# A change to a kernel

A Trainium2 kernel in raw Bass. Each change is traced through the code before it is run; then its result is given, and at the end why.

## The inputs

From the reference program:

~~~python
kernel_name = 'mk_adaln_d1_jaxref_r8_f73b33'
_drawn_inputs = setup_inputs
def setup_inputs(seed: int=0):
    np.random.seed(seed)
    _w = jnp.asarray
    def _L0_attn_setup():
        import jax, jax.numpy as jnp
        import numpy as np
        HEADS = 16
        DIM_HEAD = 128
        SCALE = 16.0
        EPS = 1e-05
        def _layernorm(x, g):
            mu = jnp.mean(x, axis=-1, keepdims=True)
            var = jnp.mean((x - mu) ** 2, axis=-1, keepdims=True)
            return (x - mu) * jax.lax.rsqrt(var + EPS) * g
        def _l2norm(t):
            return t * jax.lax.rsqrt(jnp.sum(t * t, axis=-1, keepdims=True) + 1e-12)
        key = jax.random.key(seed)
        ks = jax.random.split(key, 5)
        B, N, dim = (2, 256, 256)
        hidden = HEADS * DIM_HEAD
        x = jax.random.normal(ks[0], (B, N, dim), dtype=jnp.float32)
        g_norm = jnp.ones((dim,), dtype=jnp.float32)
        Wq = jax.random.normal(ks[1], (dim, hidden), dtype=jnp.float32) * dim ** (-0.5)
        Wkv = jax.random.normal(ks[2], (dim, 2 * DIM_HEAD), dtype=jnp.float32) * dim ** (-0.5)
        Wout = jax.random.normal(ks[3], (hidden, dim), dtype=jnp.float32) * hidden ** (-0.5)
        g_out = jnp.ones((dim,), dtype=jnp.float32)
        return {'x': x, 'g_norm': g_norm, 'Wq': Wq, 'Wkv': Wkv, 'Wout': Wout, 'g_out': g_out}
    _L0_attn_in = _L0_attn_setup()
    def _L0_ffn_setup():
        import jax, jax.numpy as jnp
        import numpy as np
        DIM = 256
        N_EXPERTS = 8
        TOP_K = 2
        key = jax.random.key(seed)
        ks = jax.random.split(key, 5)
        x = jax.random.normal(ks[0], (4, 512, DIM), dtype=jnp.float32)
        W_up = jax.random.normal(ks[1], (DIM, DIM), dtype=jnp.float32) * (1.0 / np.sqrt(DIM))
        W_down = jax.random.normal(ks[2], (DIM, DIM), dtype=jnp.float32) * (1.0 / np.sqrt(DIM))
        W_gate = jax.random.normal(ks[3], (N_EXPERTS, DIM), dtype=jnp.float32) * (1.0 / np.sqrt(DIM))
        W_expert = jax.random.normal(ks[4], (DIM, DIM), dtype=jnp.float32) * (1.0 / np.sqrt(DIM))
        return {'x': x, 'W_up': W_up, 'W_down': W_down, 'W_gate': W_gate, 'W_expert': W_expert}
    _L0_ffn_in = _L0_ffn_setup()
    _L0_c = _w((lambda *s: np.random.randn(*s).astype(np.float32) * 0.05)(16, 256))
    _L0_wmod = _w((lambda *s: np.random.randn(*s).astype(np.float32) * 0.05)(256, 6 * 256) * 256 ** (-0.5))
    _d = {'L0_attn_x': _L0_attn_in['x'], 'L0_attn_g_norm': _L0_attn_in['g_norm'], 'L0_attn_Wq': _L0_attn_in['Wq'], 'L0_attn_Wkv': _L0_attn_in['Wkv'], 'L0_attn_Wout': _L0_attn_in['Wout'], 'L0_attn_g_out': _L0_attn_in['g_out'], 'L0_ffn_W_up': _L0_ffn_in['W_up'], 'L0_ffn_W_down': _L0_ffn_in['W_down'], 'L0_ffn_W_gate': _L0_ffn_in['W_gate'], 'L0_ffn_W_expert': _L0_ffn_in['W_expert'], 'L0_c': _L0_c, 'L0_wmod': _L0_wmod}
    _x0 = _d['L0_attn_x']
    _d['L0_attn_x'] = jax.random.normal(jax.random.fold_in(jax.random.key(seed), 1), (16, 256, 256), dtype=_x0.dtype)
    del _x0
    return _d
def setup_inputs(seed=0):
    import zlib
    import numpy as np
    out = dict(_drawn_inputs(seed))
    spreads = {'L0_attn_g_norm': (1.0, 0.2), 'L0_attn_g_out': (1.0, 0.2)}
    factors = {}
    for name, (base, spread) in spreads.items():
        noise = np.random.default_rng([zlib.crc32(name.encode()), seed]).standard_normal(out[name].shape)
        drawn = base * np.exp(spread * noise) if base else spread * noise
        out[name] = jnp.asarray(drawn.astype(out[name].dtype))
    for name, factor in factors.items():
        out[name] = (out[name] * factor).astype(out[name].dtype)
    return out
~~~

## The kernel

This version passes the check below. Parts that the changes do not touch are left out, as marked.

~~~python
from contextlib import ExitStack
import concourse.bass as bass
from concourse import mybir
F32 = mybir.dt.float32
F32R = mybir.dt.float32r
ALU = mybir.AluOpType
ACT = mybir.ActivationFunctionType
B, N, D = 16, 256, 256
HEADS, DH = 16, 128
P = 128
DC = D // P
PAIRS = B // 2
TOK = 2 * N
KT = N // P
TILES = TOK // P
EXPERTS = 8
EG = D + EXPERTS
# ... lines 18 to 21 left out
NEWTON = 4
P_LN1 = 3 * TILES + NEWTON
# ... lines 24 to 28 left out
E_MOD = 8
MOD_FIX = 13
GATE = 4 + 5
def adaln_block(nc, x, g_norm_pc, wq, wkv, wo, g_out, wup_t, wdown_t, wgate_t, wexp, c_t, wmod, scratch, out):
    x_v = x.rearrange("(u b) (j p) d -> u p b j d", b=2, p=P)
    out_v = out.rearrange("(u b) (j p) d -> u p b j d", b=2, p=P)
    mod_v = scratch.rearrange("(u b) k d -> u b k d", b=2)
    with ExitStack() as ctx:
# ... lines 37 to 40 left out
        def sem(name):
            return ctx.enter_context(nc.semaphore(name))
        ps_q = psum("ps_q", [P, TOK])
        ps_s = psum("ps_s", [P, TOK])
        ps_sim = psum("ps_sim", [P, KT, TOK])
        ps_o = psum("ps_o", [P, TOK])
        ps_out = psum("ps_out", [P, TILES, D])
        ps_x = psum("ps_x", [P, TOK])
        wq_h, wq_l = sb("wq_h", [P, DC, HEADS * DH], F32R), sb("wq_l", [P, DC, HEADS * DH], F32R)
        wo_h, wo_l = sb("wo_h", [P, HEADS, D], F32R), sb("wo_l", [P, HEADS, D], F32R)
        wkv_h, wkv_l = sb("wkv_h", [P, DC, 2 * DH], F32R), sb("wkv_l", [P, DC, 2 * DH], F32R)
        wup_h, wup_l = sb("wup_h", [P, DC, D], F32R), sb("wup_l", [P, DC, D], F32R)
        wdn_h, wdn_l = sb("wdn_h", [P, DC, D], F32R), sb("wdn_l", [P, DC, D], F32R)
        weg_h, weg_l = sb("weg_h", [P, DC, EG], F32R), sb("weg_l", [P, DC, EG], F32R)
        ones = sb("ones", [P, P], F32R)
        ident = sb("ident", [P, P])
        gn = sb("gn", [P, DC])
        xn_h, xn_l = sb("xn_h", [P, DC, TOK], F32R), sb("xn_l", [P, DC, TOK], F32R)
        xc_h, xc_l = sb("xc_h", [P, DC, TOK], F32R), sb("xc_l", [P, DC, TOK], F32R)
        k_h, k_l = sb("k_h", [P, TOK], F32R), sb("k_l", [P, TOK], F32R)
        v_h, v_l = sb("v_h", [P, TILES, DH], F32R), sb("v_l", [P, TILES, DH], F32R)
        xin = sb("xin", [P, 2, KT, D])
        xin_flat = xin[:, :, :, :].rearrange("p b j d -> p (b j d)")
        ksq, kn = xin_flat[:, 0:TOK], xin_flat[:, TOK:2 * TOK]
        kr, vt = ksq, ksq
        ksq_h, ksq_l = sb("ksq_h", [P, TOK], F32R), sb("ksq_l", [P, TOK], F32R)
        mod_a = sb("mod_a", [P, 2, 2, D])
        late = sb("late", [P, 2, 2048])
        mod_b = late[:, 0, :].rearrange("p (b k d) -> p b k d", b=2, k=4)
        xres = late[:, 1, 0:1024].rearrange("p (b j d) -> p b j d", b=2, j=KT)
        ox = late[:, 1, 1024:2048].rearrange("p (b j d) -> p b j d", b=2, j=KT)
        ht_h, ht_l = sb("ht_h", [P, DC, TOK], F32R), sb("ht_l", [P, DC, TOK], F32R)
        rt_h, rt_l = sb("rt_h", [P, DC, TOK], F32R), sb("rt_l", [P, DC, TOK], F32R)
        ex = sb("ex", [P, TILES, EG])
# ... lines 75 to 82 left out
        ss = sb("ss", [P, TOK])
        ss_h, ss_l = sb("ss_h", [P, TOK], F32R), sb("ss_l", [P, TOK], F32R)
        o_work = sb("o_work", [P, 2, TOK])
        rden, on = o_work[:, 0, :], o_work[:, 1, :]
# ... lines 87 to 92 left out
        g_s, g_i, g_w = sb("g_s", [P, TILES]), sb("g_i", [P, TILES]), sb("g_w", [P, TILES])
        c_sb, c_e, c_s = sb("c_sb", [P, DC, B]), sb("c_e", [P, DC, B]), sb("c_s", [P, DC, B])
        gout16 = sq[0:B, 0:D]
        mod_rows = (pr[0:B, :, :].rearrange("b c (k d) -> b (c k) d", d=D),
                    q_work[0:B, 0, :].rearrange("b (k d) -> b k d", d=D))
        c_in, gn_in, gout_in = sem("c_in"), sem("gn_in"), sem("gout_in")
        wmod_in = [sem(f"wmod_in{n}") for n in range(3)]
# ... lines 100 to 106 stand in the diff
        w2_hi, w2_lo = sem("w2_hi"), sem("w2_lo")
        c_exp, c_chain, mod_mm, mod_fix = sem("c_exp"), sem("c_chain"), sem("mod_mm"), sem("mod_fix")
        p_ln, p_mod, p_rs = sem("p_ln"), sem("p_mod"), sem("p_rs")
        xt_tr, xnh_done, xnl_done = sem("xt_tr"), sem("xnh_done"), sem("xnl_done")
        xch_done, xcl_done = sem("xch_done"), sem("xcl_done")
        kproj_done, ksq_done, ksqh_done, ksql_done = sem("kproj_done"), sem("ksq_done"), sem("ksqh_done"), sem("ksql_done")
        ksum_done, kln_done, rk_done, kn_done, kh_done, kl_done = sem("ksum_done"), sem("kln_done"), sem("rk_done"), sem("kn_done"), sem("kh_done"), sem("kl_done")
        vproj_done, vt_done, vtr_done, vh_done, vl_done = sem("vproj_done"), sem("vt_done"), sem("vtr_done"), sem("vh_done"), sem("vl_done")
        qproj_done, sq_done, sqh_done, sql_done = sem("qproj_done"), sem("sq_done"), sem("sqh_done"), sem("sql_done")
        qsum_done, qln_done, rq_done, qn_done, qh_done, ql_done = sem("qsum_done"), sem("qln_done"), sem("rq_done"), sem("qn_done"), sem("qh_done"), sem("ql_done")
        sim_done, exp_done, ph_done, pl_done = sem("sim_done"), sem("exp_done"), sem("ph_done"), sem("pl_done")
        ss_done, ssh_done, ssl_done, den_done = sem("ss_done"), sem("ssh_done"), sem("ssl_done"), sem("den_done")
        av_done, dln_done, rden_done, on_done, oh_done, ol_done = sem("av_done"), sem("dln_done"), sem("rden_done"), sem("on_done"), sem("oh_done"), sem("ol_done")
        out_done = sem("out_done")
        oxa_done, oxd_done, e_ln, e_mod, e_rs = sem("oxa_done"), sem("oxd_done"), sem("e_ln"), sem("e_mod"), sem("e_rs")
# ... lines 122 to 128 stand in the diff
            eng.wait_ge(s, value)
        class Step:
            def __init__(self, t, t16, h, first, last, past=False):
                self.t, self.t16, self.h, self.first, self.last, self.past = t, t16, h, first, last, past
            def n(self, d, per=1, k=None):
                k = per if k is None else k
# ... lines 135 to 140 left out
        def run(eng, step):
            for h in range(HEADS):
                step(Step(0, 0, h, True, False))
            with eng.Fori(1, PAIRS - 1) as t:
                t16 = t * HEADS
                for h in range(HEADS):
                    step(Step(t, t16, h, False, False))
            for h in range(HEADS):
# ... lines 149 to 154 stand in the diff
            def load_x(u):
                sp.wait_ge(kl_done, u)
                sp.wait_ge(vtr_done, u)
                sp.dma_start(xin[:, :, :, :], x_v[u]).then_inc(xin_in, 16)
                sp.dma_start(mod_a[:, :, :, :], mod_v[u, :, 0:2, :].partition_broadcast(P)).then_inc(moda_in, 16)
            def load_late(w):
                after(sp, e_mod, w * E_MOD)
                sp.dma_start(mod_b, mod_v[w, :, 2:6, :].partition_broadcast(P)).then_inc(modb_in, 16)
                sp.dma_start(xres, x_v[w]).then_inc(xres_in, 16)
            def store(w):
                sp.wait_ge(e_mod, w * E_MOD + E_MOD)
                sp.dma_start(out_v[w], ox).then_inc(out_stored, 16)
# ... lines 167 to 169 left out
            for n, place in enumerate((pr, q_work, o_work)):
                sp.dma_start(place[:, :, :], wmod_v[:, :, n * 512:(n + 1) * 512]).then_inc(wmod_in[n], 16)
            sp.dma_start(gout16, g_out.partition_broadcast(B)).then_inc(gout_in, 16)
            sp.dma_start(gn[:, :], g_norm_pc).then_inc(gn_in, 16)
            sp.dma_start(ss[:, :].rearrange("p (c n) -> p c n", c=DC),
                         wkv.rearrange("(c p) n -> p c n", p=P)).then_inc(wkv_in, 16)
            wq_v = wq.rearrange("(c p) n -> c p n", p=P)
# ... lines 177 to 197 stand in the diff
                load_late(t - 1)
                load_x(t + 1)
# ... lines 200 to 208 stand in the diff
                pe.matmul(o, wh, mh, start=start, stop=False, **kw)
                pe.matmul(o, wh, ml, start=False, stop=False, **kw)
                return pe.matmul(o, wl, mh, start=False, stop=stop, **kw)
            def project(o, wh, wl, cols, xh, xl):
                for c in range(DC):
                    last = mm3(o, wh[:, c, cols], wl[:, c, cols], xh[:, c, :], xl[:, c, :], c == 0, c == DC - 1)
                return last
# ... lines 216 to 218 left out
            def scores(s):
# ... lines 220 to 222 left out
                for c in range(KT):
                    after(pe, exp_done, s.n(-1, KT, c + 1))
                    for b in range(2):
                        kt = slice((b * KT + c) * P, (b * KT + c + 1) * P)
                        tok = slice(b * N, (b + 1) * N)
                        last = mm3(ps_sim[:, c, tok], k_h[:, kt], k_l[:, kt], q_h[:, tok], q_l[:, tok], True, True)
# ... lines 229 to 235 left out
            def attend(s):
# ... lines 237 to 241 left out
                for b in range(2):
                    tok = slice(b * N, (b + 1) * N)
                    for c in range(KT):
                        i = b * KT + c
                        last = mm3(ps_o[:, tok], v_h[:, i, :], v_l[:, i, :], pr_h[:, par, c, tok], pr_l[:, par, c, tok],
                                   c == 0, c == KT - 1)
                last.then_inc(av_done, 1)
            def softmax_sums(s):
                pe.wait_ge(ssl_done, s.n(-1))
                if s.has(1):
                    pe.wait_ge(qln_done, s.n(1))
                column_sums(ss_h[:, :], ss_l[:, :]).then_inc(den_done, 1)
# ... lines 254 to 260 left out
            def out_project(s):
                pe.wait_ge(ol_done, s.n(-2))
                if s.h == 2:
                    after(pe, oxa_done, s.t)
                    after(pe, oxd_done, s.t)
                    if s.first:
                        pe.wait_ge(w_lo, 4)
                h = (s.h - 2) % HEADS
                for j in range(TILES):
                    tile = slice(j * P, (j + 1) * P)
                    last = mm3(ps_out[:, j, :], o_h[:, tile], o_l[:, tile], wo_h[:, h, :], wo_l[:, h, :],
                               h == 0 and j % 2 == 0, h == HEADS - 1, skip_group_check=True)
                last.then_inc(out_done, 1)
# ... lines 274 to 287 stand in the diff
                project(ps_x[:, :], wkv_h, wkv_l, slice(0, DH), xn_h, xn_l).then_inc(kproj_done, 1)
            def k_norm(u, s):
                pe.wait_ge(ksql_done, u + 1)
                if s is not None:
# ... lines 292 to 335 stand in the diff
                else:
                    pe.wait_ge(f_done, w * TILES + KT)
# ... lines 338 to 344 stand in the diff
                h, t = s.h, s.t
                if not s.first:
# ... lines 347 to 398 left out
            for n, (place, bank) in enumerate(((pr, ps_sim[:, 0, :]), (q_work, ps_sim[:, 1, :]), (o_work, ps_o[:, :]))):
                pe.wait_ge(wmod_in[n], 16)
                for c in range(DC):
                    last = pe.matmul(bank[0:B, :], c_s[:, c, :], place[:, c, :], start=(c == 0), stop=(c == DC - 1))
                last.then_inc(mod_mm, 1)
            pe.wait_ge(const_done, 1)
            for c in range(DC):
# ... lines 406 to 426 stand in the diff
            h_transpose(w, 1)
            up(w, 0)
# ... lines 429 to 431 left out
            shared(w, 0, True)
            shared(w, 1, True)
        @block.scalar
        def _(act):
            def copy(o, i, **kw):
                return act.activation(o, i, ACT.Copy, **kw)
# ... lines 438 to 454 left out
            def q_rsqrt(s):
                act.wait_ge(qsum_done, s.n(1))
                after(act, qn_done, s.n(0))
                rsqrt(rq, ps_s[:, :], eps_q, qln_done, rq_done, s.n(1))
# ... lines 459 to 466 left out
            def squares(s):
                act.wait_ge(qproj_done, s.n(1))
                after(act, sql_done, s.n(0))
                act.activation(sq[:, :], ps_q[:, :], ACT.Square).then_inc(sq_done, 1)
                after(act, qsum_done, s.n(0))
                act.activation(sq_h[:, :], ps_q[:, :], ACT.Square).then_inc(sqh_done, 1)
            def xn_hi(u, c):
                act.wait_ge(xt_tr, u * DC + c + 1)
# ... lines 475 to 481 stand in the diff
                act.wait_ge(xnh_done, u * DC + DC)
                copy(xc_h[:, :, :], xn_h[:, :, :].bitcast(F32)).then_inc(xch_done, 1)
            def k_squares(u):
                act.wait_ge(kproj_done, u + 1)
                act.activation(ksq, ps_x[:, :], ACT.Square).then_inc(ksq_done, 1)
                act.activation(ksq_h[:, :], ps_x[:, :], ACT.Square).then_inc(ksqh_done, 1)
# ... lines 488 to 497 left out
            def p_rsqrt(u, k):
                ln_rsqrt(ln_p, p_ln, u * P_LN + (k * P_LN1 + 2 * TILES), p_rs, u * 4 + 2 * k)
            def e_rsqrt(w, k):
                ln_rsqrt(ln_e, e_ln, w * E_LN + (k * E_LN1 + 2 * TILES), e_rs, w * 4 + 2 * k)
            def k_hi(u, s):
                act.wait_ge(kn_done, u + 1)
                if s is not None:
                    act.wait_ge(sim_done, s.n(0, KT))
# ... lines 506 to 518 stand in the diff
                copy(ox[:, 0, :, :], ps_out[:, 0:KT, :]).then_inc(oxa_done, 1)
            def h_hi(w, c):
# ... lines 521 to 537 stand in the diff
            def guesses(s):
                h, t = s.h, s.t
                if not s.last:
# ... lines 541 to 589 left out
            def step(s):
# ... lines 591 to 597 left out
                if s.has(1):
                    q_rsqrt(s)
                guesses(s)
                if s.h == 14 and not s.last:
                    x_move(s.t + 1, s)
                consume_a(s)
                ss_hi(s)
# ... lines 605 to 610 stand in the diff
            act.wait_ge(eps_done, 3)
            p_rsqrt(0, 0)
            act.wait_ge(wkv_in, 16)
            copy(wkv_h[:, :, :], ss[:, :].rearrange("p (c n) -> p c n", c=DC)).then_inc(wkv_hi, 1)
            act.wait_ge(stage_in[0], 16)
            copy(wq_h[:, 0, :], late[:, 0, :]).then_inc(w_hi, 1)
            act.wait_ge(stage_in[1], 16)
            copy(wq_h[:, 1, :], late[:, 1, :]).then_inc(w_hi, 1)
            p_rsqrt(0, 1)
            act.wait_ge(gn_in, 16)
            xn_hi(0, 0)
# ... lines 622 to 637 stand in the diff
            o_hi(END[1])
            take_out(PAIRS - 1, END[1])
            e_rsqrt(PAIRS - 1, 0)
            e_rsqrt(PAIRS - 1, 1)
            for c in range(DC):
                h_hi(PAIRS - 1, c)
# ... lines 644 to 649 left out
        def _(dve):
            def sub(o, a, b):
                return dve.tensor_tensor(o, a, b, ALU.subtract)
# ... lines 653 to 683 left out
            def sq_lo(s):
                dve.wait_ge(sqh_done, s.n(1))
                sub(sq_l[:, :], sq[:, :], sq_h[:, :].bitcast(F32)).then_inc(sql_done, 1)
# ... lines 687 to 702 left out
            def first_stats(u, i):
                if i == 0:
                    dve.wait_ge(xin_in, u * 16 + 16)
                ln_stats(xin, i, ln_p, p_ln)
            def first_means(u):
                ln_means(ln_p, p_ln, u * P_LN)
            def first_newton(u):
                newton(ln_p, p_ln, u * P_LN + 2 * TILES, p_rs, u * 4 + 2)
            def p_apply(u, i):
# ... lines 712 to 718 stand in the diff
                ln_means(ln_p, p_ln, u * P_LN + P_LN1)
            def second_newton(u):
# ... lines 721 to 727 stand in the diff
                    dve.wait_ge(qproj_done, s.n(1))
                dve.wait_ge(xnl_done, u * DC + DC)
                dve.tensor_copy(xc_l[:, :, :], xn_l[:, :, :].bitcast(F32)).then_inc(xcl_done, 1)
            def k_norms(u):
                dve.wait_ge(rk_done, u + 1)
                dve.tensor_tensor(kn, ps_x[:, :], kr, ALU.mult).then_inc(kn_done, 1)
            def k_lo(u):
                dve.wait_ge(kh_done, u + 1)
# ... lines 736 to 742 stand in the diff
                after(dve, out_stored, w * 16)
                dve.tensor_copy(ox[:, 1, :, :], ps_out[:, KT:2 * KT, :]).then_inc(oxd_done, 1)
            def third_stats(w, i):
                if i % KT == 0:
                    dve.wait_ge(oxd_done if i else oxa_done, w + 1)
                ln_stats(ox, i, ln_e, e_ln)
# ... lines 749 to 774 left out
            def fourth_apply(w):
                for j in range(KT):
                    normal_tile(ox[:, 1, j, :], xres[:, 1, j, :], ln_e, KT + j).then_inc(e_ln, 1)
            def fourth_scale(w, j):
                scale_tile(ox[:, 0, j, :], xres[:, 0, j, :], ln_e, j, mod_b[:, 0, 2, :]).then_inc(e_ln, 1)
            def fourth_shift(w):
                dve.wait_ge(e_ln, w * E_LN + E_LN1 + E_READY + KT)
                for j in range(KT):
# ... lines 783 to 792 stand in the diff
                dve.memset(g_w[:, :], 0.0)
                for j in range(TILES):
                    dve.max(top[:, j, :], ex[:, j, D:EG]).then_inc(gate, 1)
                dve.wait_ge(gate, w * GATE + 4)
                dve.tensor_tensor(g_d[:, :, :], top[:, :, 0:2], top[:, :, 0:1].to_broadcast([P, TILES, 2]),
                                  ALU.subtract).then_inc(gate, 1)
            def gate_weight(w):
# ... lines 800 to 804 left out
                dve.tensor_tensor(g_r[:, :, :], g_e[:, :, :], g_i[:, :].unsqueeze(2).to_broadcast([P, TILES, 2]),
                                  ALU.mult).then_inc(gate, 1)
                dve.wait_ge(gate, w * GATE + 8)
                dve.tensor_tensor(g_w[:, :], g_r[:, :, 0], g_r[:, :, 1], ALU.add).then_inc(gate, 1)
            def combine(w, b):
                dve.wait_ge(shared_done, w * 2 + b + 1)
                if b == 0:
# ... lines 812 to 818 stand in the diff
                if not s.last:
                    if at == (1, 3):
# ... lines 821 to 926 left out
            def step(s):
# ... lines 928 to 938 left out
                    q_lo(s)
# ... lines 940 to 945 stand in the diff
            dve.memset(fones, ONE).then_inc(ones_done, 1)
# ... lines 947 to 949 left out
            dve.tensor_scalar(c_e[:, :, :], c_e[:, :, :], 1.0, None, ALU.add).then_inc(c_chain, 1)
# ... lines 951 to 953 left out
            dve.tensor_tensor(c_s[:, :, :], c_sb[:, :, :], c_s[:, :, :], ALU.mult).then_inc(c_chain, 1)
            for i in range(TILES):
                first_stats(0, i)
            first_means(0)
# ... lines 958 to 1011 stand in the diff
            take_out(w, END[1])
# ... lines 1013 to 1031 left out
                relu_lo(w, m_)
            gate_top(w)
# ... lines 1034 to 1039 stand in the diff
                return pool.tensor_tensor(o, a, b, op)
            def rows(m):
                return m.unsqueeze(1).to_broadcast([P, KT, D])
            def p_sum(s):
                pool.wait_ge(exp_done, s.n(0, KT))
                after(pool, ssl_done, s.n(-1))
                tt(ss[:, :], pr[:, 0, :], pr[:, 1, :], ALU.add).then_inc(ss_done, 1)
# ... lines 1047 to 1052 left out
            def modulate_in(u, b, k):
                if k == 0:
                    pool.wait_ge(p_ln, u * P_LN + (P_LN1 - TILES + (b + 1) * KT))
                    pool.wait_ge(moda_in, u * 16 + 16)
                    tt(xin[:, b, :, :], xin[:, b, :, :], rows(mod_a[:, b, 1, :]), ALU.mult).then_inc(p_mod, 1)
                else:
                    pool.wait_ge(p_mod, u * P_MOD + (2 * b + 1))
                    tt(xin[:, b, :, :], xin[:, b, :, :], rows(mod_a[:, b, 0, :]), ALU.add).then_inc(p_mod, 1)
            def ksq_lo(u):
                pool.wait_ge(ksqh_done, u + 1)
                tt(ksq_l[:, :], ksq, ksq_h[:, :].bitcast(F32), ALU.subtract).then_inc(ksql_done, 1)
# ... lines 1064 to 1079 left out
            def finish(w, b, k):
                if k == 0:
                    pool.wait_ge(f_done, w * TILES + (b + 1) * KT)
                    tt(ox[:, b, :, :], ox[:, b, :, :], rows(mod_b[:, b, 3, :]), ALU.mult).then_inc(e_mod, 1)
                else:
                    pool.wait_ge(e_mod, w * E_MOD + (4 + 2 * b + 1))
                    tt(ox[:, b, :, :], ox[:, b, :, :], xres[:, b, :, :], ALU.add).then_inc(e_mod, 1)
# ... lines 1087 to 1110 left out
                between(s, 1)
            pool.memset(ident[:, :], 0.0).then_inc(const_zero, 1)
# ... lines 1113 to 1125 stand in the diff
                src = stage2[:, 0:DC * n].rearrange("p (c n) -> p c n", c=DC)
                pool.wait_ge(w2_in, 32 + 16 * i)
# ... lines 1128 to 1135 stand in the diff
            w = PAIRS - 1
            for k in range(2):
# ... lines 1138 to 1146 stand in the diff
    import concourse.bacc as bacc
    from concourse.bass_utils import run_bass_kernel_spmd
    nc = bacc.Bacc("TRN2", target_bir_lowering=False, num_devices=1)
    arrays = {
        "x": L0_attn_x, "g_norm_pc": np.transpose(np.reshape(L0_attn_g_norm, (DC, P))), "wq": L0_attn_Wq, "wkv": L0_attn_Wkv, "wo": L0_attn_Wout,
        "g_out": L0_attn_g_out, "wup_t": np.transpose(L0_ffn_W_up), "wdown_t": np.transpose(L0_ffn_W_down),
# ... lines 1153 to 1157 left out
    scratch = nc.dram_tensor("modulation", (B, 6, D), F32, kind="Internal").ap()
# ... lines 1159 to 1162 left out
~~~

## The check

Each version is built for the chip and then run in the instruction-level simulator with its race detector on. The run must end, and the outputs must be finite and agree with the reference within bounds. A version can fail by a data race, a semaphore race, a deadlock, NaN or inf, wrong values, a read of memory that it has not written, or a refusal by the build. The simulator fills memory that was never written with NaN and refuses most reads of bytes that still belong to an earlier tile.

## Change 1, to the kernel above

~~~diff
--- before.py
+++ after.py
@@ -100,7 +100,7 @@
         wkv_in, w2_in = sem("wkv_in"), sem("w2_in")
         stage_in = [sem("stage_in0"), sem("stage_in1")]
         xin_in, moda_in, xres_in, modb_in = sem("xin_in"), sem("moda_in"), sem("xres_in"), sem("modb_in")
-        out_stored, mod_stored = sem("out_stored"), sem("mod_stored")
+        out_stored, moda_stored, modb_stored = sem("out_stored"), sem("moda_stored"), sem("modb_stored")
         const_zero, const_done, ones_done, eps_done = sem("const_zero"), sem("const_done"), sem("ones_done"), sem("eps_done")
         w_hi, w_lo = sem("w_hi"), sem("w_lo")
         wkv_hi, wkv_lo = sem("wkv_hi"), sem("wkv_lo")
@@ -122,7 +122,8 @@
         h_tr, hh_done, hl_done = sem("h_tr"), sem("hh_done"), sem("hl_done")
         up_done, rh_done, rl_done = sem("up_done"), sem("rh_done"), sem("rl_done")
         xg_done, ex_done, gate, gate_exp = sem("xg_done"), sem("ex_done"), sem("gate"), sem("gate_exp")
-        shared_done, f_done = sem("shared_done"), sem("f_done")
+        shared_done, f_done, tail_done = sem("shared_done"), sem("f_done"), sem("tail_done")
+        start_mod = sem("start_mod")
         def after(eng, s, value):
             if isinstance(value, int) and value <= 0:
                 return
@@ -149,6 +150,24 @@
                 step(Step(PAIRS - 1, (PAIRS - 1) * HEADS, h, False, True))
         END = [Step(PAIRS, PAIRS * HEADS, h, False, True, past=True) for h in range(2)]
         START = [Step(0, 0, h, False, False) for h in (-2, -1)]
+        def start(u):
+            return isinstance(u, int) and u == 0
+        def final(w):
+            return isinstance(w, int) and w == PAIRS - 1
+        def xt_bank(u, c):
+            return ps_q[:, :] if start(u) and c == 1 else ps_x[:, :]
+        def v_bank(u):
+            return ps_out[:, 0:KT, :].rearrange("p j d -> p (j d)") if start(u) else ps_x[:, :]
+        def vtr_bank(u):
+            return ps_out[:, KT:TILES, :].rearrange("p j d -> p (j d)") if start(u) else ps_x[:, :]
+        def vt_place(u):
+            return on if start(u) else vt
+        def ht_bank(w, c):
+            return (ps_q, ps_s)[c][:, :] if final(w) else ps_x[:, :]
+        def pair_bank(w, i):
+            return ps_sim[:, i, :] if final(w) else ps_x[:, :]
+        def ex_bank(w, j):
+            return ((ps_q, ps_s, ps_o, ps_x)[j] if final(w) else ps_x)[:, 0:EG]
         block = ctx.enter_context(nc.Block())
         @block.sync
         def _(sp):
@@ -177,21 +196,27 @@
             wo_v = wo.rearrange("(g h p) n -> g p h n", g=2, p=P)
             for i in range(2):
                 sp.dma_start(late[:, i, :], wq_v[i]).then_inc(stage_in[i], 16)
-            sp.wait_ge(mod_stored, 32)
-            sp.dma_start(mod_a[:, :, :, :], mod_v[0, :, 0:2, :].partition_broadcast(P)).then_inc(moda_in, 16)
-            for i in range(2):
-                sp.wait_ge(w_lo, i + 1)
-                sp.dma_start(late[:, i, :].rearrange("p (h n) -> p h n", n=D), wo_v[i]).then_inc(stage_in[i], 16)
             stage2 = ex[:, :, :].rearrange("p j n -> p (j n)")
-            for i, w in enumerate((None, wup_t, wdown_t)):
+            def load_w2(i, w):
                 after(sp, w2_lo, i)
-                if w is None:
+                if i == 0:
                     place = stage2[:, 0:DC * EG].rearrange("p (c n) -> p c n", c=DC)
-                    sp.dma_start(place[:, :, 0:D], wexp.rearrange("(c p) n -> p c n", p=P)).then_inc(w2_in, 16)
+                    sp.dma_start(place[:, :, 0:D], w.rearrange("(c p) n -> p c n", p=P)).then_inc(w2_in, 16)
                     sp.dma_start(place[:, :, D:EG], wgate_t.rearrange("(c p) n -> p c n", p=P)).then_inc(w2_in, 16)
                 else:
                     sp.dma_start(stage2[:, 0:DC * D].rearrange("p (c n) -> p c n", c=DC),
                                  w.rearrange("(c p) n -> p c n", p=P)).then_inc(w2_in, 16)
+            def load_wo(i):
+                sp.wait_ge(w_lo, i + 1)
+                sp.dma_start(late[:, i, :].rearrange("p (h n) -> p h n", n=D), wo_v[i]).then_inc(stage_in[i], 16)
+            load_w2(0, wexp)
+            sp.wait_ge(moda_stored, 16)
+            sp.dma_start(mod_a[:, :, :, :], mod_v[0, :, 0:2, :].partition_broadcast(P)).then_inc(moda_in, 16)
+            load_w2(1, wup_t)
+            load_wo(0)
+            load_w2(2, wdown_t)
+            load_wo(1)
+            sp.wait_ge(modb_stored, 32)
             load_x(1)
             sp.wait_ge(w_lo, 4)
             with sp.Fori(1, PAIRS - 1) as t:
@@ -200,9 +225,13 @@
                 store(t - 1)
             load_late(PAIRS - 2)
             store(PAIRS - 2)
-            load_late(PAIRS - 1)
-            store(PAIRS - 1)
-            sp.wait_ge(out_stored, 16 * PAIRS)
+            w = PAIRS - 1
+            load_late(w)
+            sp.wait_ge(e_mod, w * E_MOD + 6)
+            sp.dma_start(out_v[w][:, 0], ox[:, 0, :, :]).then_inc(out_stored, 16)
+            sp.wait_ge(tail_done, 2)
+            sp.dma_start(out_v[w][:, 1], ox[:, 1, :, :]).then_inc(out_stored, 16)
+            sp.wait_ge(out_stored, 16 * (PAIRS + 1))
         @block.tensor
         def _(pe):
             def mm3(o, wh, wl, mh, ml, start, stop, **kw):
@@ -274,14 +303,14 @@
             def x_transpose(u, c, first):
                 if c == 0:
                     pe.wait_ge(p_ln, u * P_LN + P_LN)
-                if isinstance(u, int) and u == 0:
-                    after(pe, xnl_done, c)
-                elif first:
-                    pe.wait_ge(xnl_done, u * DC + c) if c else pe.wait_ge(vl_done, u)
-                else:
-                    pe.wait_ge(f_done, (u - 1) * TILES) if c else pe.wait_ge(ex_done, (u - 1) * TILES)
+                if not start(u):
+                    if first:
+                        pe.wait_ge(xnl_done, u * DC + c) if c else pe.wait_ge(vl_done, u)
+                    else:
+                        pe.wait_ge(f_done, (u - 1) * TILES) if c else pe.wait_ge(ex_done, (u - 1) * TILES)
                 for i in range(TILES):
-                    last = pe.transpose(ps_x[:, i * P:(i + 1) * P], xin[:, i // KT, i % KT, c * P:(c + 1) * P], ident[:, :])
+                    last = pe.transpose(xt_bank(u, c)[:, i * P:(i + 1) * P], xin[:, i // KT, i % KT, c * P:(c + 1) * P],
+                                        ident[:, :])
                 last.then_inc(xt_tr, 1)
             def k_project(u):
                 pe.wait_ge(xnl_done, u * DC + DC)
@@ -292,44 +321,49 @@
                     after(pe, dln_done, s.n(-1))
                 column_sums(ksq_h[:, :], ksq_l[:, :]).then_inc(ksum_done, 1)
             def v_project(u):
-                pe.wait_ge(kn_done, u + 1)
-                project(ps_x[:, :], wkv_h, wkv_l, slice(DH, 2 * DH), xn_h, xn_l).then_inc(vproj_done, 1)
+                if not start(u):
+                    pe.wait_ge(kn_done, u + 1)
+                project(v_bank(u), wkv_h, wkv_l, slice(DH, 2 * DH), xn_h, xn_l).then_inc(vproj_done, 1)
             def v_transpose(u):
                 pe.wait_ge(vt_done, u + 1)
                 for i in range(TILES):
-                    last = pe.transpose(ps_x[:, i * P:(i + 1) * P], vt[:, i * P:(i + 1) * P], ident[:, :])
+                    last = pe.transpose(vtr_bank(u)[:, i * P:(i + 1) * P], vt_place(u)[:, i * P:(i + 1) * P], ident[:, :])
                 last.then_inc(vtr_done, 1)
             def h_transpose(w, c):
                 if c == 0:
                     pe.wait_ge(e_ln, w * E_LN + E_LN)
                     pe.wait_ge(e_mod, w * E_MOD + 4)
-                    if isinstance(w, int) and w == PAIRS - 1:
-                        pe.wait_ge(f_done, w * TILES)
-                    else:
+                    if not final(w):
                         pe.wait_ge(vl_done, w + 2)
-                else:
+                elif not final(w):
                     pe.wait_ge(hl_done, w * DC + c)
                 for i in range(TILES):
-                    last = pe.transpose(ps_x[:, i * P:(i + 1) * P], ox[:, i // KT, i % KT, c * P:(c + 1) * P], ident[:, :])
+                    last = pe.transpose(ht_bank(w, c)[:, i * P:(i + 1) * P], ox[:, i // KT, i % KT, c * P:(c + 1) * P],
+                                        ident[:, :])
                 last.then_inc(h_tr, 1)
             def up(w, m):
                 if m == 0:
                     pe.wait_ge(hl_done, w * DC + DC)
-                else:
+                elif not final(w):
                     pe.wait_ge(rl_done, w * DC + m)
-                project(ps_x[:, :], wup_h, wup_l, slice(m * P, (m + 1) * P), ht_h, ht_l).then_inc(up_done, 1)
+                project(pair_bank(w, m), wup_h, wup_l, slice(m * P, (m + 1) * P), ht_h, ht_l).then_inc(up_done, 1)
             def expert(w, j):
-                if j == 0:
-                    pe.wait_ge(rl_done, w * DC + DC)
-                else:
-                    pe.wait_ge(ex_done, w * TILES + j)
+                if not final(w):
+                    if j == 0:
+                        pe.wait_ge(rl_done, w * DC + DC)
+                    else:
+                        pe.wait_ge(ex_done, w * TILES + j)
+                elif j == TILES - 1:
+                    pe.wait_ge(f_done, w * TILES)
                 tile = slice(j * P, (j + 1) * P)
                 for c in range(DC):
-                    last = mm3(ps_x[:, 0:EG], ht_h[:, c, tile], ht_l[:, c, tile], weg_h[:, c, :], weg_l[:, c, :],
+                    last = mm3(ex_bank(w, j), ht_h[:, c, tile], ht_l[:, c, tile], weg_h[:, c, :], weg_l[:, c, :],
                                c == 0, c == DC - 1)
                 last.then_inc(xg_done, 1)
-            def shared(w, b, last):
-                if b == 0 and last:
+            def shared(w, b, last_pair):
+                if final(w):
+                    pe.wait_ge(rl_done, w * DC + DC)
+                elif b == 0 and last_pair:
                     pe.wait_ge(ex_done, w * TILES + TILES)
                 elif b == 0:
                     pe.wait_ge(xnl_done, (w + 2) * DC + 1)
@@ -338,7 +372,7 @@
                 for j in range(KT):
                     tile = slice((b * KT + j) * P, (b * KT + j + 1) * P)
                     for c in range(DC):
-                        last = mm3(ps_x[:, j * D:(j + 1) * D], rt_h[:, c, tile], rt_l[:, c, tile],
+                        last = mm3(pair_bank(w, b)[:, j * D:(j + 1) * D], rt_h[:, c, tile], rt_l[:, c, tile],
                                    wdn_h[:, c, :], wdn_l[:, c, :], c == 0, c == DC - 1)
                 last.then_inc(shared_done, 1)
             def piece_a(s):
@@ -406,21 +440,22 @@
                 x_transpose(0, c, True)
             pe.wait_ge(wkv_lo, 1)
             k_project(0)
+            pe.wait_ge(mod_fix, MOD_FIX)
+            v_project(0)
             pe.wait_ge(ones_done, 2)
-            k_norm(0, None)
-            v_project(0)
-            v_transpose(0)
             pe.wait_ge(w_lo, 2)
             pe.wait_ge(xch_done, 1)
             pe.wait_ge(xcl_done, 1)
             q_project(START[0])
+            k_norm(0, None)
+            v_transpose(0)
             pe.wait_ge(kln_done, 1)
             q_norm(START[1])
             q_project(START[1])
             run(pe, step)
             attend(END[0])
+            softmax_sums(END[0])
             out_project(END[0])
-            softmax_sums(END[0])
             out_project(END[1])
             w = PAIRS - 1
             h_transpose(w, 0)
@@ -475,7 +510,7 @@
                 if c == 0:
                     after(act, vproj_done, u)
                     after(act, xcl_done, u)
-                copy(xn_h[:, c, :], ps_x[:, :], scale=gn[:, c:c + 1]).then_inc(xnh_done, 1)
+                copy(xn_h[:, c, :], xt_bank(u, c), scale=gn[:, c:c + 1]).then_inc(xnh_done, 1)
             def x_move(u, s):
                 if s is not None:
                     act.wait_ge(qproj_done, s.n(1))
@@ -506,13 +541,14 @@
                 copy(k_h[:, :], kn).then_inc(kh_done, 1)
             def v_copy(u):
                 act.wait_ge(vproj_done, u + 1)
-                act.wait_ge(kn_done, u + 1)
-                copy(vt, ps_x[:, :]).then_inc(vt_done, 1)
+                if not start(u):
+                    act.wait_ge(kn_done, u + 1)
+                copy(vt_place(u), v_bank(u)).then_inc(vt_done, 1)
             def v_hi(u, s):
                 act.wait_ge(vtr_done, u + 1)
                 if s is not None:
                     after(act, av_done, s.n(-1))
-                copy(v_h[:, :, :].rearrange("p i d -> p (i d)"), ps_x[:, :]).then_inc(vh_done, 1)
+                copy(v_h[:, :, :].rearrange("p i d -> p (i d)"), vtr_bank(u)).then_inc(vh_done, 1)
             def take_out(w, s):
                 act.wait_ge(out_done, s.n(-2))
                 after(act, out_stored, w * 16)
@@ -521,17 +557,17 @@
                 act.wait_ge(h_tr, w * DC + c + 1)
                 if c == 0:
                     after(act, xg_done, w * TILES)
-                copy(ht_h[:, c, :], ps_x[:, :]).then_inc(hh_done, 1)
+                copy(ht_h[:, c, :], ht_bank(w, c)).then_inc(hh_done, 1)
             def relu_hi(w, m):
                 act.wait_ge(up_done, w * DC + m + 1)
                 if m == 0:
                     after(act, shared_done, w * 2)
-                act.activation(rt_h[:, m, :], ps_x[:, :], ACT.Relu).then_inc(rh_done, 1)
+                act.activation(rt_h[:, m, :], pair_bank(w, m), ACT.Relu).then_inc(rh_done, 1)
             def take_expert(w, j):
                 act.wait_ge(xg_done, w * TILES + j + 1)
                 if j == 0:
                     after(act, f_done, w * TILES)
-                copy(ex[:, j, :], ps_x[:, 0:EG]).then_inc(ex_done, 1)
+                copy(ex[:, j, :], ex_bank(w, j)).then_inc(ex_done, 1)
             def gate_exps(w):
                 act.wait_ge(gate, w * GATE + 5)
                 act.activation(g_e[:, :, :], g_d[:, :, :], ACT.Exp).then_inc(gate_exp, 1)
@@ -605,6 +641,9 @@
                 if s.has(-1):
                     den_recip(s)
                 consume_b(s)
+            def wo_hi(i):
+                act.wait_ge(stage_in[i], 32)
+                copy(wo_h[:, 8 * i:8 * (i + 1), :], late[:, i, :].rearrange("p (h n) -> p h n", n=D)).then_inc(w_hi, 1)
             act.preload_act_table_set("natural_log_exp_and_others")
             act.wait_ge(c_in, 16)
             act.activation(c_e[:, :, :], c_sb[:, :, :], ACT.Exp, scale=-1.0).then_inc(c_exp, 1)
@@ -622,16 +661,15 @@
             xn_hi(0, 1)
             x_move(0, None)
             k_squares(0)
+            v_copy(0)
+            act.wait_ge(modb_stored, 32)
+            wo_hi(0)
+            squares(START[1])
             k_rsqrt(0)
-            v_copy(0)
             k_hi(0, None)
             v_hi(0, None)
-            for i in range(2):
-                act.wait_ge(stage_in[i], 32)
-                copy(wo_h[:, 8 * i:8 * (i + 1), :], late[:, i, :].rearrange("p (h n) -> p h n", n=D)).then_inc(w_hi, 1)
-                if i == 0:
-                    squares(START[1])
-                    q_rsqrt(START[1])
+            q_rsqrt(START[1])
+            wo_hi(1)
             run(act, step)
             o_hi(END[0])
             den_recip(END[0])
@@ -712,7 +750,7 @@
                 x_i = xin[:, i // KT, i % KT, :]
                 normal_tile(x_i, x_i, ln_p, i).then_inc(p_ln, 1)
             def second_stats(u, i):
-                if i % KT == 0:
+                if i % KT == 0 and not (start(u) and i == 0):
                     dve.wait_ge(p_mod, u * P_MOD + 2 * (i // KT) + 2)
                 ln_stats(xin, i, ln_p, p_ln)
             def second_means(u):
@@ -721,7 +759,7 @@
                 newton(ln_p, p_ln, u * P_LN + P_LN1 + 2 * TILES, p_rs, u * 4 + 4)
             def xn_lo(u, c):
                 dve.wait_ge(xnh_done, u * DC + c + 1)
-                dve.scalar_tensor_tensor(xn_l[:, c, :], ps_x[:, :], gn[:, c:c + 1], xn_h[:, c, :].bitcast(F32),
+                dve.scalar_tensor_tensor(xn_l[:, c, :], xt_bank(u, c), gn[:, c:c + 1], xn_h[:, c, :].bitcast(F32),
                                          ALU.mult, ALU.subtract).then_inc(xnl_done, 1)
             def x_move(u, s):
                 if s is not None:
@@ -736,7 +774,7 @@
                 sub(k_l[:, :], kn, k_h[:, :].bitcast(F32)).then_inc(kl_done, 1)
             def v_lo(u):
                 dve.wait_ge(vh_done, u + 1)
-                sub(v_l[:, :, :].rearrange("p i d -> p (i d)"), ps_x[:, :],
+                sub(v_l[:, :, :].rearrange("p i d -> p (i d)"), vtr_bank(u),
                     v_h[:, :, :].rearrange("p i d -> p (i d)").bitcast(F32)).then_inc(vl_done, 1)
             def take_out(w, s):
                 dve.wait_ge(out_done, w * HEADS + HEADS)
@@ -783,10 +821,10 @@
                     shift_tile(ox[:, 0, j, :], ox[:, 0, j, :], ln_e, j, mod_b[:, 0, 1, :]).then_inc(e_ln, 1)
             def h_lo(w, c):
                 dve.wait_ge(hh_done, w * DC + c + 1)
-                sub(ht_l[:, c, :], ps_x[:, :], ht_h[:, c, :].bitcast(F32)).then_inc(hl_done, 1)
+                sub(ht_l[:, c, :], ht_bank(w, c), ht_h[:, c, :].bitcast(F32)).then_inc(hl_done, 1)
             def relu_lo(w, m):
                 dve.wait_ge(rh_done, w * DC + m + 1)
-                dve.scalar_tensor_tensor(rt_l[:, m, :], ps_x[:, :], 0.0, rt_h[:, m, :].bitcast(F32),
+                dve.scalar_tensor_tensor(rt_l[:, m, :], pair_bank(w, m), 0.0, rt_h[:, m, :].bitcast(F32),
                                          ALU.max, ALU.subtract).then_inc(rl_done, 1)
             def gate_top(w):
                 dve.wait_ge(ex_done, w * TILES + TILES)
@@ -812,7 +850,8 @@
                     dve.wait_ge(gate, w * GATE + GATE)
                 for j in range(KT):
                     i = b * KT + j
-                    dve.scalar_tensor_tensor(ox[:, b, j, :], ex[:, i, 0:D], g_w[:, i:i + 1], ps_x[:, j * D:(j + 1) * D],
+                    dve.scalar_tensor_tensor(ox[:, b, j, :], ex[:, i, 0:D], g_w[:, i:i + 1],
+                                             pair_bank(w, b)[:, j * D:(j + 1) * D],
                                              ALU.mult, ALU.add).then_inc(f_done, 1)
             def between(s, slot):
                 t, at = s.t, (s.h, slot)
@@ -940,6 +979,15 @@
                 between(s, 3)
                 if s.has(-1):
                     o_norm(s)
+            def wq_lo(i):
+                dve.wait_ge(w_hi, i + 1)
+                sub(wq_l[:, i, :], late[:, i, :], wq_h[:, i, :].bitcast(F32)).then_inc(w_lo, 1)
+            def wo_lo(i):
+                dve.wait_ge(w_hi, i + 3)
+                sub(wo_l[:, 8 * i:8 * (i + 1), :], late[:, i, :].rearrange("p (h n) -> p h n", n=D),
+                    wo_h[:, 8 * i:8 * (i + 1), :].bitcast(F32)).then_inc(w_lo, 1)
+            def rows(m):
+                return m.unsqueeze(1).to_broadcast([P, KT, D])
             dve.memset(eps_ln[:, :], LN_EPS).then_inc(eps_done, 1)
             dve.memset(eps_q[:, :], L2_EPS / (SCALE * SCALE) * ONE).then_inc(eps_done, 1)
             dve.memset(eps_k[:, :], L2_EPS * ONE).then_inc(eps_done, 1)
@@ -958,54 +1006,64 @@
             first_newton(0)
             for i in range(TILES):
                 p_apply(0, i)
-            dve.wait_ge(wkv_hi, 1)
-            sub(wkv_l[:, :, :], ss[:, :].rearrange("p (c n) -> p c n", c=DC), wkv_h[:, :, :].bitcast(F32)).then_inc(wkv_lo, 1)
             banks = (ps_sim[0:B, 0, :], ps_sim[0:B, 1, :], ps_o[0:B, :])
-            m = mod_a[0:B, :, :, :].rearrange("b e k d -> b (e k) d")
-            dve.wait_ge(mod_mm, 3)
-            dve.wait_ge(gout_in, 16)
-            n_fix = 0
+            fixed = 0
             def row(k):
                 return mod_rows[k // 4][:, k % 4, :]
             def fix(ins):
-                nonlocal n_fix
-                n_fix += 1
+                nonlocal fixed
+                fixed += 1
                 ins.then_inc(mod_fix, 1)
-                dve.wait_ge(mod_fix, n_fix)
+            dve.wait_ge(mod_mm, 1)
             fix(dve.tensor_copy(row(0), banks[0][:, 0:D]))
             fix(dve.tensor_scalar(row(1), banks[0][:, D:2 * D], 1.0, None, ALU.add))
-            for k, src in ((2, banks[1][:, 0:D]), (5, banks[2][:, D:2 * D])):
-                fix(dve.tensor_scalar(m[:, 0, :], src, 0.0, 2.0, ALU.is_ge, ALU.mult))
-                fix(dve.scalar_tensor_tensor(m[:, 1, :], m[:, 0, :], -1.0, src, ALU.add, ALU.mult))
-                fix(dve.tensor_scalar(m[:, 1, :], m[:, 1, :], 0.25, None, ALU.max))
-                fix(dve.scalar_tensor_tensor(row(k), m[:, 0, :], -1.0, m[:, 1, :], ALU.add, ALU.mult))
+            dve.wait_ge(wkv_hi, 1)
+            sub(wkv_l[:, :, :], ss[:, :].rearrange("p (c n) -> p c n", c=DC), wkv_h[:, :, :].bitcast(F32)).then_inc(wkv_lo, 1)
+            dve.wait_ge(mod_mm, 3)
+            dve.wait_ge(gout_in, 16)
+            dve.wait_ge(wkv_lo, 1)
+            gates = ((2, banks[1][:, 0:D], ss[0:B, 0:D]), (5, banks[2][:, D:2 * D], ss[0:B, D:2 * D]))
+            for k, g, two in gates:
+                fix(dve.tensor_scalar(two, g, 0.0, 2.0, ALU.is_ge, ALU.mult))
+            fix(dve.tensor_copy(row(3), banks[1][:, D:2 * D]))
+            dve.wait_ge(mod_fix, fixed - 1)
+            for k, g, two in gates:
+                fix(dve.scalar_tensor_tensor(row(k), two, -1.0, g, ALU.add, ALU.mult))
+            fix(dve.tensor_scalar(row(4), banks[2][:, 0:D], 1.0, None, ALU.add))
+            dve.wait_ge(mod_fix, fixed - 1)
+            for k, g, two in gates:
+                fix(dve.tensor_scalar(row(k), row(k), 0.25, None, ALU.max))
+            dve.wait_ge(mod_fix, fixed)
+            for k, g, two in gates:
+                fix(dve.scalar_tensor_tensor(row(k), two, -1.0, row(k), ALU.add, ALU.mult))
+            dve.wait_ge(mod_fix, fixed)
             fix(dve.tensor_tensor(row(2), row(2), gout16, ALU.mult))
-            fix(dve.tensor_copy(row(3), banks[1][:, D:2 * D]))
-            fix(dve.tensor_scalar(row(4), banks[2][:, 0:D], 1.0, None, ALU.add))
-            assert n_fix == MOD_FIX
-            for i in range(2):
-                dve.wait_ge(w_hi, i + 1)
-                sub(wq_l[:, i, :], late[:, i, :], wq_h[:, i, :].bitcast(F32)).then_inc(w_lo, 1)
+            assert fixed == MOD_FIX
+            dve.wait_ge(moda_in, 16)
+            dve.wait_ge(p_ln, P_LN1)
+            for k, op in ((1, ALU.mult), (0, ALU.add)):
+                dve.tensor_tensor(xin[:, 0, :, :], xin[:, 0, :, :], rows(mod_a[:, 0, k, :]), op).then_inc(start_mod, 1)
+                dve.wait_ge(start_mod, 2 - k)
             for i in range(TILES):
                 second_stats(0, i)
             second_means(0)
             second_newton(0)
             for i in range(TILES):
                 p_apply(0, i)
+            wq_lo(0)
             dve.wait_ge(gn_in, 16)
             xn_lo(0, 0)
             xn_lo(0, 1)
             x_move(0, None)
+            wq_lo(1)
             k_norms(0)
+            sq_lo(START[1])
             k_lo(0)
             v_lo(0)
-            sq_lo(START[1])
+            wo_lo(0)
             q_norms(START[1])
             q_lo(START[1])
-            for i in range(2):
-                dve.wait_ge(w_hi, i + 3)
-                sub(wo_l[:, 8 * i:8 * (i + 1), :], late[:, i, :].rearrange("p (h n) -> p h n", n=D),
-                    wo_h[:, 8 * i:8 * (i + 1), :].bitcast(F32)).then_inc(w_lo, 1)
+            wo_lo(1)
             run(dve, step)
             o_norm(END[0])
             w = PAIRS - 1
@@ -1034,6 +1092,10 @@
             gate_weight(w)
             combine(w, 0)
             combine(w, 1)
+            dve.wait_ge(f_done, w * TILES + TILES)
+            dve.tensor_tensor(ox[:, 1, :, :], ox[:, 1, :, :], rows(mod_b[:, 1, 3, :]), ALU.mult).then_inc(tail_done, 1)
+            dve.wait_ge(tail_done, 1)
+            dve.tensor_tensor(ox[:, 1, :, :], ox[:, 1, :, :], xres[:, 1, :, :], ALU.add).then_inc(tail_done, 1)
         @block.gpsimd
         def _(pool):
             def tt(o, a, b, op):
@@ -1113,13 +1175,8 @@
             pool.wait_ge(const_zero, 1)
             pool.affine_select(out=ident[:, :], in_=ident[:, :], compare_op=ALU.not_equal, fill=1.0, base=0,
                                pattern=[[-1, P]], channel_multiplier=1).then_inc(const_done, 1)
-            pool.wait_ge(mod_fix, MOD_FIX)
-            pool.dma_start(scratch[:, 0:4, :], mod_rows[0]).then_inc(mod_stored, 16)
-            pool.dma_start(scratch[:, 4:6, :], mod_rows[1]).then_inc(mod_stored, 16)
-            for b in range(2):
-                for k in range(2):
-                    modulate_in(0, b, k)
-            ksq_lo(0)
+            pool.wait_ge(mod_fix, 2)
+            pool.dma_start(scratch[:, 0:2, :], mod_rows[0][:, 0:2, :]).then_inc(moda_stored, 16)
             def split2(i):
                 stage2 = ex[:, :, :].rearrange("p j n -> p (j n)")
                 hi, lo, n = ((weg_h, weg_l, EG), (wup_h, wup_l, D), (wdn_h, wdn_l, D))[i]
@@ -1128,8 +1185,18 @@
                 pool.tensor_copy(hi[:, :, :], src).then_inc(w2_hi, 1)
                 pool.wait_ge(w2_hi, i + 1)
                 tt(lo[:, :, :], src, hi[:, :, :].bitcast(F32), ALU.subtract).then_inc(w2_lo, 1)
-            for i in range(3):
-                split2(i)
+            split2(0)
+            pool.wait_ge(mod_fix, MOD_FIX)
+            pool.dma_start(scratch[:, 2:4, :], mod_rows[0][:, 2:4, :]).then_inc(modb_stored, 16)
+            pool.dma_start(scratch[:, 4:6, :], mod_rows[1]).then_inc(modb_stored, 16)
+            pool.wait_ge(p_ln, P_LN1)
+            pool.wait_ge(moda_in, 16)
+            for k, op in ((1, ALU.mult), (0, ALU.add)):
+                tt(xin[:, 1, :, :], xin[:, 1, :, :], rows(mod_a[:, 1, k, :]), op).then_inc(p_mod, 2)
+                pool.wait_ge(p_mod, 2 * (2 - k))
+            split2(1)
+            ksq_lo(0)
+            split2(2)
             run(pool, step)
             o_lo(END[0])
             o_lo(END[1])
@@ -1138,9 +1205,8 @@
                 residual(w, k)
             for k in range(2):
                 modulate_mlp(w, k)
-            for b in range(2):
-                for k in range(2):
-                    finish(w, b, k)
+            for k in range(2):
+                finish(w, 0, k)
 def kernel(L0_attn_x, L0_attn_g_norm, L0_attn_Wq, L0_attn_Wkv, L0_attn_Wout, L0_attn_g_out, L0_ffn_W_up,
            L0_ffn_W_down, L0_ffn_W_gate, L0_ffn_W_expert, L0_c, L0_wmod):
     import numpy as np
~~~

### Trace

1. Hunks in order.
 - Semaphores: `mod_stored` splits into `moda_stored`, `modb_stored`; `tail_done`, `start_mod` are new.
 - Helpers: for u == 0, `ps_q`, both banks of `ps_out` and `on`; for w == 7, `ps_q`, `ps_s`, `ps_o`, `ps_sim`, `ps_x`.
 - Sync: weight staging through `ex` and `late` is reordered; the last output goes out as two DMAs.
 - Tensor: waits drop where banks changed; start order changes; `softmax_sums(END[0])` precedes `out_project(END[0])`.
 - Scalar: new banks, `wo_hi`, a wait on `modb_stored`.
 - Vector: new banks, gate arithmetic through `ss`, modulation of `xin[:, 0]`, final tail on `ox[:, 1]`.
 - Pool: two-part store, modulation of `xin[:, 1]`, interleaved `split2`, `finish` for b = 0 only.

2. Count of `mod_fix`. Rows 0 and 1 give 2; two `is_ge` give 4; row 3 gives 5, and the wait is for 4. Two products give 7, row 4 gives 8, wait 7. Two `max` give 10, wait 10. Two products give 12, wait 12. The row 2 product gives 13 = `MOD_FIX`. VectorE is strict FIFO by the Trainium skill's PSUM page, and the increments sit on the producing instructions, so waiting for `fixed - 1` covers both producers. The arithmetic is (two−1)·g = |g|, max with 0.25, times the sign: the old values.

3. Are the bytes under those operations free? `two` uses `ss[0:B, ...]`, which held wkv. The copy is covered by `wkv_hi` 1 and the subtraction by `dve.wait_ge(wkv_lo, 1)`. Rows 0 and 1 overwrite `pr[0:16, 0, :]` after `mod_mm` 1, when the matmuls reading `pr` are complete. PE may then be writing `ps_sim[:, 1]` while DVE reads `ps_sim[:, 0]`: different banks. Rows 2 to 5 follow `mod_mm` 3. Each vector op has at most one PSUM tensor, and all start at partition 0. Closed.

4. Stores. Pool waits `mod_fix` 2 and stores rows 0:2; DVE meanwhile writes only other rows. The rest goes out after 13, with `modb_stored` reaching 32. Who overwrites `pr`, `q_work`, `sq`? ACT waits `modb_stored` 32 before `squares(START[1])` and `q_rsqrt`; DVE `q_norms` follows that chain. The first store is ordered by `moda_stored` 16, the `mod_a` load, `moda_in`, then the whole pair-0 chain. Sync waits `modb_stored` 32 before any `load_late`.

5. Modulation of pair 0. DVE waits `moda_in` 16 and `p_ln` 16 (`P_LN1` = 3·4+4). Scale raises `start_mod` to 1, wait 1; shift raises it to 2, wait 2. So `second_stats(0, 0)` may skip `p_mod`. Pool does b = 1 with `.then_inc(p_mod, 2)`: wait 2, then 4. `second_stats(0, 2)` waits 0 + 2·1 + 2 = 4. Pair 1 begins from 4, as four unit increments gave. Is an increment of 2 legal on a compute instruction? The Trainium skill's overview says compute semaphores increment by 1. Whether the builder enforces that is not shown by the code; this remains a risk, not a finding.

6. Pair-0 PSUM. Transpose 0 goes to `ps_x`, transpose 1 to `ps_q`. `k_project(0)` waits `xnl_done` 2, so both have been read before `ps_x` is rewritten or `q_project` writes `ps_q`. `v_project(0)` writes `ps_out[:, 0:2]`, 512 fp32, exactly one bank; `v_transpose` writes the other. K stays in `ps_x` until `k_norms`. The next `ps_x` writer, `x_transpose(1, 0, True)`, waits `vl_done` 1, and `v_lo(0)` follows `k_norms(0)`.

7. Is `on` free for V? It is in `o_work`, which held wmod. `v_copy(0)` waits `vproj_done`, and PE had waited `mod_fix` 13 before `v_project(0)`; that implies `mod_mm` 3. `v_transpose(0)` reads it before any attention on the same PE stream. The first `out_project` overwrites `ps_out` only after `w_lo` 4; DVE raises that after `v_lo(0)`, which waited `vh_done`. Closed. `load_x(1)` waits `kl_done` 1 and `vtr_done` 1; `kl` follows the reads of `ksq`, `kr` and `kn`.

8. Is there a cycle at start? PE: `k_project`, `mod_fix` 13, `v_project`, `w_lo` 2, xc, `q_project`, `k_norm`, `v_transpose`, `kln`, `q_norm`.
 ACT: `k_squares`, `v_copy`, `modb_stored`, `wo_hi(0)`, `squares`, `k_rsqrt`, `k_hi`, `v_hi`, `q_rsqrt`, `wo_hi(1)`.
 DVE: `wq_lo(0)`, `xn_lo`, `x_move`, `wq_lo(1)`, `k_norms`, `sq_lo`, `k_lo`, `v_lo`, `wo_lo(0)`, `q_norms`.
 `wo_hi(0)` needs `stage_in[0]` 32, from Sync after `w2_lo` 1 and `w_lo` 1: `split2(0)` and `wq_lo(0)`, both earlier than anything waiting on ACT there. `k_norm` needs `ksql_done`, from pool after `split2(1)`, which needs w2_in 48; Sync issues that load after `w2_lo` 1. `wo_hi(1)` needs `w_lo` 2 and, through `load_w2(2)`, `w2_lo` 2; both come. `q_norm` needs `sql_done`, after `k_norms`, which needs `rk_done`, after `squares`; `squares` needs `qproj_done` 1, already issued before `k_norm`. No cycle.

9. Staging. `w_hi` runs wq0, wq1, wo0, wo1; `wo_lo(i)` waits i+3, that is 3 and 4. `late[:, i]` is refilled after `w_lo` i+1. `ex` is refilled after `w2_lo` i, with totals 32, 48, 64 matching `32 + 16 * i`. All match.

10. The END swap. `softmax_sums(END[0])` writes `ps_s` for head 15. Could ACT still be reading head 14's sums? `out_project(END[0])` waited for head 14's `ol_done`, which followed that read; it is now later. The preceding `attend(END[0])` overwrites `ps_o`, whose head-14 value is consumed with `rden`; its waits are in lines 237 to 241, left out. A wait there on `on_done` for head 14 would order the read through `rden_done`, and the single `ps_o` buffer needs one before and after the change, since no printed wait stands ahead of `attend(END[0])`. `ssl_done` for head 15 does not depend on `out_project(END[0])` in any printed line. No fault shown.

11. Final pair, w = 7. `h_transpose` writes `ps_q` and `ps_s`; head 15's `ps_s` reader precedes its `ol_done`, awaited in `out_project(END[1])`. `up` waits `hl_done` 16 and uses the two banks of `ps_sim`, whose scores head 15's softmax has already consumed. Experts 0 to 2 reuse `ps_q`, `ps_s` after that same `hl_done`, and `ps_o` after its reading. Expert 3 waits `f_done` 28 for `ps_x`. `shared` waits `rl_done` 16 before rewriting the `ps_sim` banks. Each ACT and DVE reader uses the same helper; the hi/lo pair is serialized by its semaphore.

12. Last output. `e_mod` gets 4 from residual and modulate, then 2 from `finish(7, 0, k)`: 62 = 7·8+6, what Sync awaits. DVE waits `f_done` 32, multiplies `ox[:, 1]`, waits `tail_done` 1, adds `xres`; Sync waits 2. `out_stored` is 7·16 + 32 = 144 = 16·9. Shapes of `out_v[w][:, 0]` and `ox[:, 0]` are both [128, 2, 256].

13. Dynamic indices: `start` and `final` test `isinstance(u, int)`, so Fori values take the old path; w = 6 and u = 1 also do. `mm3`'s own `start` parameter never calls the helper.

14. Weighing: no printed line gives a race, cycle or wrong value. The riskiest new access is V in `ps_out` and `on`; `pe.wait_ge(w_lo, 4)` and the PE wait on `mod_fix` 13 close it. The remainder is the increment of 2 and the unseen waits of `attend`. The forecast is a pass.

Verdict before the run: it passes the check (chance of passing: 85 in 100).

### Result

The version passed the check.

## Why change 1 passed

A near version failed with a semaphore race:

~~~text
SemaphoreRace: Pool (I-6982) increments semaphore 115:mod_stored from 16 to 32 and is not ordered after SP (I-65)'s wait for it >= 16, which can be met by Pool (I-6976) (incremented it to 16) and also by this update: on hardware the wait may pass after either.
~~~

From that version to this one:

~~~diff
--- before.py
+++ after.py
@@ -101,5 +101,5 @@
         stage_in = [sem("stage_in0"), sem("stage_in1")]
         xin_in, moda_in, xres_in, modb_in = sem("xin_in"), sem("moda_in"), sem("xres_in"), sem("modb_in")
-        out_stored, mod_stored = sem("out_stored"), sem("mod_stored")
+        out_stored, moda_stored, modb_stored = sem("out_stored"), sem("moda_stored"), sem("modb_stored")
         const_zero, const_done, ones_done, eps_done = sem("const_zero"), sem("const_done"), sem("ones_done"), sem("eps_done")
         w_hi, w_lo = sem("w_hi"), sem("w_lo")
@@ -211,5 +211,5 @@
                 sp.dma_start(late[:, i, :].rearrange("p (h n) -> p h n", n=D), wo_v[i]).then_inc(stage_in[i], 16)
             load_w2(0, wexp)
-            sp.wait_ge(mod_stored, 16)
+            sp.wait_ge(moda_stored, 16)
             sp.dma_start(mod_a[:, :, :, :], mod_v[0, :, 0:2, :].partition_broadcast(P)).then_inc(moda_in, 16)
             load_w2(1, wup_t)
@@ -217,5 +217,5 @@
             load_w2(2, wdown_t)
             load_wo(1)
-            sp.wait_ge(mod_stored, 48)
+            sp.wait_ge(modb_stored, 32)
             load_x(1)
             sp.wait_ge(w_lo, 4)
@@ -663,5 +663,5 @@
             k_squares(0)
             v_copy(0)
-            act.wait_ge(mod_stored, 48)
+            act.wait_ge(modb_stored, 32)
             wo_hi(0)
             squares(START[1])
@@ -1177,5 +1177,5 @@
                                pattern=[[-1, P]], channel_multiplier=1).then_inc(const_done, 1)
             pool.wait_ge(mod_fix, 2)
-            pool.dma_start(scratch[:, 0:2, :], mod_rows[0][:, 0:2, :]).then_inc(mod_stored, 16)
+            pool.dma_start(scratch[:, 0:2, :], mod_rows[0][:, 0:2, :]).then_inc(moda_stored, 16)
             def split2(i):
                 stage2 = ex[:, :, :].rearrange("p j n -> p (j n)")
@@ -1188,6 +1188,6 @@
             split2(0)
             pool.wait_ge(mod_fix, MOD_FIX)
-            pool.dma_start(scratch[:, 2:4, :], mod_rows[0][:, 2:4, :]).then_inc(mod_stored, 16)
-            pool.dma_start(scratch[:, 4:6, :], mod_rows[1]).then_inc(mod_stored, 16)
+            pool.dma_start(scratch[:, 2:4, :], mod_rows[0][:, 2:4, :]).then_inc(modb_stored, 16)
+            pool.dma_start(scratch[:, 4:6, :], mod_rows[1]).then_inc(modb_stored, 16)
             pool.wait_ge(p_ln, P_LN1)
             pool.wait_ge(moda_in, 16)
~~~

The easiest break is the split store of the modulation rows. Pool issues rows 0:2 after `mod_fix` 2. Later it issues two more stores, with `split2(0)` and `pool.wait_ge(mod_fix, MOD_FIX)` between but no wait on the first store or on anything that SP does after its wait: the `w2_in` 32 that `split2(0)` awaits comes from loads that SP issues before it.

Here the first store alone raises `moda_stored`, so `sp.wait_ge(moda_stored, 16)` can be met only by that store's full count. The other two raise `modb_stored` to 32, and both its waits ask for that whole total.

The near version put all three on `mod_stored`, 16 each, total 48, with waits for 16 and 48. Its message names the fault: the update from 16 to 32 is not ordered after SP's wait for 16, which that update can also meet. The two semaphores in the diff remove this second way to meet the wait.

The deciding rule is in the message: a wait must not be open to a later, unordered increment. The Trainium skill's DMA page gives the chip reason. Engines finish independently, so increments of two DMAs in flight can fill one count before the first has landed. In the near version SP could then load `mod_a` from rows not yet stored in `scratch` (not run on a chip).

The trace in hindsight. The forecast was right, but step 4 only recited the waits: it counted `modb_stored` to 32 and never asked why the stores need two semaphores. Step 14 then named V in `ps_out` and `on` as the riskiest access.

Step 8 is false in "both earlier than anything waiting on ACT there": `wq_lo(0)` itself has `dve.wait_ge(w_hi, i + 1)`, met by ACT's first `w_hi` copy. No cycle follows, since ACT issues that copy before `wo_hi(0)`.

The recounts of `mod_fix` 13, `e_mod` 62 and `out_stored` 144 hold. The pass settles, for build and simulator only, the increment of 2 on `p_mod` in step 5 and step 10's doubt, which rested on the left-out waits of `attend`.

To carry over. When one group of DMA stores is split so that an early part is awaited alone, check that no later store, ordered neither after that wait nor after the increments that it counts, raises the same semaphore; a wait below the full total needs its own semaphore or such an order.
